# A change to a kernel

A Trainium2 kernel in Tile for eight cores. Each change is traced through the code before it is run; then its result is given, and at the end why.

## The inputs

From the reference program:

~~~python
kernel_name = 'mk_xattn_ffn_d1_seqx_r8_46d296'
~~~

The reference program's inputs, by name, type and shape, before any split over the cores:

~~~text
x: bfloat16 [4, 256, 128]
ctx_1024: bfloat16 [4, 1601, 128]
L0_xattn_Wq: bfloat16 [128, 128]
L0_xattn_bq: bfloat16 [128]
L0_xattn_Wk: bfloat16 [128, 128]
L0_xattn_bk: bfloat16 [128]
L0_xattn_Wv: bfloat16 [128, 128]
L0_xattn_bv: bfloat16 [128]
L0_ffn_router_weight: bfloat16 [8, 128]
L0_ffn_router_bias: bfloat16 [8]
L0_ffn_gate_up_proj: bfloat16 [8, 128, 512]
L0_ffn_gate_up_bias: bfloat16 [8, 512]
L0_ffn_down_proj: bfloat16 [8, 256, 128]
L0_ffn_down_bias: bfloat16 [8, 128]
~~~

## The kernel

This version passes the check below.

~~~python
import math
import concourse.bass as bass
from concourse import mybir
from concourse.masks import make_identity
from concourse.replica_groups import get_cc_xor_peer_info
BF = mybir.dt.bfloat16
F32 = mybir.dt.float32
ALU = mybir.AluOpType
ACT = mybir.ActivationFunctionType
AX = mybir.AxisListType
ET = mybir.EngineType
P = 128
NK = 1601
NB = 13
TAIL = NK - 12 * P
NA = 7
WA = NA * P
WB = NK - WA
E = 8
SCALE = 1.0 / (128.0 ** 0.5)
ALPHA = 1.702
LIMIT = 7.0
CAP = LIMIT / (1.0 + math.exp(-ALPHA * LIMIT))
def input_shard_spec():
    return {
        "x": (("core_a", "core_b"), "hbm", None),
        "ctx_1024": (("core_a", "core_b"), None, None),
    }
def perm(ap):
    return ap.rearrange("p (q t) -> p t q", t=2)
def kernel(tc, ins, outs):
    nc = tc.nc
    ins = {k: v.ap() if hasattr(v, "ap") and callable(v.ap) else v[:] for k, v in ins.items()}
    out = outs[0][:]
    out_v = out.rearrange("b (q t) d -> q b (t d)", t=2)
    with (
        tc.sbuf_pool(name="sb", bufs=1) as sb,
        tc.tile_pool(name="wk", bufs=2) as wk,
        tc.psum_pool(name="pa", bufs=1) as pa,
    ):
        every = sb.tile([P, 4, 2, P], BF, name="every")
        mine = sb.tile([P, P], BF, name="mine")
        engines = {ET.PE, ET.Activation, ET.DVE, ET.Pool, ET.SP}
        with tc.manual_schedule(engines=engines):
            t = loads(tc, nc, ins, sb, every)
        with tc.collective(
            replica_groups=[list(range(8))], shared_outs=[every[:]], sems=1
        ) as cc:
            (recv,) = cc.sems
            with tc.manual_schedule(engines=engines):
                body(tc, nc, t, sb, wk, pa, mine)
            for arm in tc.SwitchCoreId([ET.Pool], n=128):
                rank = arm.logical % 8
                base = arm.logical - rank
                if rank == 0:
                    inc = 2 * sum(
                        bin(get_cc_xor_peer_info(base + r, r).peer_dma_mask).count("1")
                        for r in range(1, 8)
                    )
                    cc.wait_entry_barrier(synchronizes=[every[:]])
                    for t in range(2):
                        nc.gpsimd.tensor_copy(
                            every[0:64, 0, t, :], mine[64 * t : 64 * t + 64, :]
                        )
                    cc.wait_inc(recv, inc, acquire=[every[:]])
                else:
                    info = get_cc_xor_peer_info(arm.logical, rank)
                    b, h = rank // 2, rank % 2
                    for t in range(2):
                        cc.remote_dma(
                            every[64 * h : 64 * h + 64, b, t, :],
                            mine[64 * t : 64 * t + 64, :],
                            remote_sem=recv,
                            pid=info.peer_pid,
                            routing_id=info.peer_routing_id,
                            dma_engine_mask=info.peer_dma_mask,
                        )
            nc.sync.dma_start(out=out_v, in_=every[:].rearrange("p b t d -> p b (t d)"))
class T:
    pass
def loads(tc, nc, ins, sb, every):
    t = T()
    def mk(name, shape, dt=BF):
        x = sb.tile(list(shape), dt, name=name)
        setattr(t, name, x)
        return x
    xt = mk("xt", (P, P))
    xp = mk("xp", (P, P))
    wq = mk("wq", (P, P))
    wkk = mk("wkk", (P, P))
    wv = mk("wv", (P, P))
    cx = [mk(f"cx{i}", (P, 4, P)) for i in range(3)]
    cxt = mk("cxt", (P, P))
    bk = mk("bk", (P, 1))
    bq = mk("bq", (P, 1))
    bvb = mk("bvb", (P, P))
    rw = mk("rw", (8, P))
    rbb = mk("rbb", (P, 8))
    gu = mk("gu", (P, E, 512))
    gub = mk("gub", (P, 256))
    dn = mk("dn", (P, E, 2, P))
    dnb = mk("dnb", (P, E, P))
    ident = mk("ident", (P, P))
    ctx = ins["ctx_1024"][0]
    cv = ctx[0 : 12 * P, :].rearrange("(p j) d -> p j d", j=12)
    xv = ins["x"][0].rearrange("(p t) d -> t p d", t=2)
    nc.gpsimd.dma_start(out=wkk[:], in_=ins["L0_xattn_Wk"])
    nc.sync.dma_start(out=xt[:], in_=ins["x"][0])
    nc.sync.dma_start(out=wq[:], in_=ins["L0_xattn_Wq"])
    nc.scalar.preload_act_table_set("natural_log_exp_and_others")
    for i in range(3):
        nc.sync.dma_start(out=cx[i][:], in_=cv[:, 4 * i : 4 * i + 4, :])
    nc.sync.dma_start(out=cxt[0:TAIL, :], in_=ctx[12 * P : NK, :])
    nc.sync.dma_start(out=wv[:], in_=ins["L0_xattn_Wv"])
    zero = mk("zero", (P, 512))
    nc.vector.memset(zero[:], 0.0)
    nc.vector.memset(ident[:], 0.0)
    nc.vector.memset(gub[:], 0.0)
    nc.vector.memset(gub[32:33, :], 1.0)
    epst = mk("epst", (P, 1), F32)
    nc.vector.memset(epst[:], 1e-5)
    vv = mk("vv", (P, NB, P + 1))
    nc.vector.memset(vv[:, :, P : P + 1], 1.0)
    ecst = mk("ecst", (P, 1), F32)
    nc.vector.memset(ecst[:], 2.718281828459045)
    sel8 = mk("sel8", (P, 8), F32)
    nc.vector.memset(sel8[:], 3.0e38)
    nc.vector.memset(dnb[:], 0.0)
    nc.gpsimd.affine_select(
        out=ident[:],
        in_=ident[:],
        compare_op=ALU.not_equal,
        fill=1.0,
        base=0,
        pattern=[[-1, P]],
        channel_multiplier=1,
    )
    with nc.allow_non_contiguous_dma(reason="bias columns"):
        nc.gpsimd.dma_start(out=bq[:], in_=ins["L0_xattn_bq"].rearrange("(p o) -> p o", o=1))
        nc.gpsimd.dma_start(out=bk[:], in_=ins["L0_xattn_bk"].rearrange("(p o) -> p o", o=1))
    nc.gpsimd.dma_start(
        out=bvb[:],
        in_=ins["L0_xattn_bv"].rearrange("(o d) -> o d", o=1).to_broadcast([P, P]),
    )
    nc.gpsimd.dma_start(
        out=rbb[:],
        in_=ins["L0_ffn_router_bias"].rearrange("(o d) -> o d", o=1).to_broadcast([P, 8]),
    )
    nc.gpsimd.memset(every[:], 0.0)
    nc.sync.dma_start(out=xp[0:64, :], in_=xv[0])
    nc.sync.dma_start(out=xp[64:128, :], in_=xv[1])
    nc.sync.dma_start(out=rw[:], in_=ins["L0_ffn_router_weight"])
    nc.sync.dma_start(
        out=gub[0:16, :], in_=ins["L0_ffn_gate_up_bias"].rearrange("e (s n) -> (e s) n", n=256)
    )
    nc.sync.dma_start(
        out=dnb[0:1, :, :], in_=ins["L0_ffn_down_bias"].rearrange("(o e) h -> o e h", o=1)
    )
    nc.sync.dma_start(out=gu[:], in_=ins["L0_ffn_gate_up_proj"].rearrange("e h n -> h e n"))
    nc.sync.dma_start(
        out=dn[:],
        in_=ins["L0_ffn_down_proj"].rearrange("e (i c) h -> i e c h", c=2),
    )
    pr = mk("pr", (P, NB * P))
    nc.gpsimd.memset(pr[:, NK:], 0.0)
    mk("pid", (P, P))
    mk("sel", (P, 16))
    return t
def ln_stats(nc, wk, epst, xin, after_stats=lambda: None, one_step=False):
    st = wk.tile([P, 6], F32, name="st")
    mv = wk.tile([P, 2], F32, name="mv")
    rs = wk.tile([P, 1], F32, name="rs")
    nc.vector.bn_stats(out=st[:], in_=xin)
    after_stats()
    nc.vector.bn_aggr(out=mv[:], in_=st[:])
    if one_step:
        nc.scalar.activation(rs[:], mv[:, 1:2], ACT.Abs_reciprocal_sqrt, bias=epst)
    else:
        nc.scalar.activation(rs[:], mv[:, 1:2], ACT.Ln, bias=epst)
        nc.scalar.activation(rs[:], rs[:], ACT.Exp, scale=-0.5)
    return mv, rs
def body(tc, nc, t, sb, wk, pa, mine):
    z, el, rl, l_ps, rwT = attention(tc, nc, t, sb, wk, pa)
    experts(tc, nc, t, sb, wk, pa, mine, z, el, rl, l_ps, rwT)
def bank(pool, name, dt=F32, shape=(P, 512), tag="a", bufs=3):
    return pool.tile(list(shape), dt, name=name, tag=tag, bufs=bufs)
def attention(tc, nc, t, sb, wk, pa):
    ident = t.ident
    vv, cx, zero = t.vv, (t.cx0, t.cx1, t.cx2), t.zero
    def col(name):
        return sb.tile([P, 1], F32, name=name)
    def warm(dst, n, w=P):
        for _ in range(n):
            nc.tensor.matmul(dst[:, 0:w], lhsT=zero[:, 0:P], rhs=zero[:, 0:w], start=True, stop=True)
    rwT = sb.tile([P, 8], BF, name="rwT")
    with tc.psum_pool(name="pe", bufs=1) as pe:
        dmy = pe.tile([P, 512], F32, name="dmy", tag="d")
        t0b = pe.tile([P, 1024], BF, name="t0b")
        t1 = pe.tile([P, 1024], BF, name="t1")
        t2 = pe.tile([P, 1024], BF, name="t2")
        cxT = sb.tile([P, NK], BF, name="cxT")
        def ctx_T(i, tt, lo=0, hi=4):
            for j in range(lo, hi):
                nc.tensor.transpose(tt[:, j * P : (j + 1) * P], cx[i][:, j, :], ident[:])
            if i == 2 and hi == 4:
                nc.tensor.transpose(
                    tt[:, 512 : 512 + TAIL], t.cxt[0:TAIL, :], ident[0:TAIL, 0:TAIL]
                )
        def ctx_E(eng, i, tt, lo=0, hi=None):
            hi = hi or (512 if i < 2 else 512 + TAIL)
            eng(cxT[:, 512 * i + lo : 512 * i + hi], tt[:, lo:hi])
        def v_block(k0, k1):
            v_ps = bank(pa, f"v_ps{k0}", F32, (P, 4, P))
            n = TAIL if k0 == 12 else P
            m = k1 - k0
            for k in range(k0, k1):
                nc.tensor.matmul(
                    v_ps[0:n, k - k0, :],
                    lhsT=cxT[:, k * P : k * P + n],
                    rhs=t.wv[:],
                    start=True,
                    stop=True,
                )
            return lambda: nc.scalar.copy(vv[0:n, k0:k1, 0:P], v_ps[0:n, 0:m, :])
        mv1, rs1 = ln_stats(nc, wk, t.epst[:], t.xt[:])
        warm(dmy, 5, 512)
        wq_ps = bank(pa, "wq_ps", BF)
        wk_ps = bank(pa, "wk_ps", BF)
        nc.tensor.transpose(wq_ps[:, 0:P], t.wq[:], ident[:])
        nc.tensor.transpose(wk_ps[:, 0:P], t.wkk[:], ident[:])
        wqT = sb.tile([P, P], BF, name="wqT")
        wkT = sb.tile([P, P], BF, name="wkT")
        nc.scalar.copy(wqT[:], wq_ps[:, 0:P])
        nc.vector.tensor_copy(wkT[:], wk_ps[:, 0:P])
        xn = sb.tile([P, P], BF, name="xn")
        nc.vector.tensor_scalar(xn[:], t.xt[:], mv1[:, 0:1], rs1[:], ALU.subtract, ALU.mult)
        q_ps = bank(pa, "q_ps", tag="o", bufs=1)
        warm(q_ps, 2)
        t0a = pe.tile([P, 1024], BF, name="t0a", tag="d")
        ctx_T(0, t0a, 0, 2)
        m_ps = bank(pa, "m_ps")
        nc.tensor.matmul(m_ps[:, 0:P], lhsT=wqT[:], rhs=wkT[:], start=True, stop=True)
        mg = sb.tile([P, P], BF, name="mg")
        nc.scalar.mul(mg[:], m_ps[:, 0:P], SCALE)
        ctx_E(nc.vector.tensor_copy, 0, t0a, 0, 256)
        ctx_T(0, t0b, 2, 3)
        xn_ps = bank(pa, "xn_ps", BF)
        nc.tensor.transpose(xn_ps[:, 0:P], xn[:], ident[:])
        ctx_T(0, t0b, 3, 4)
        xnT = sb.tile([P, P], BF, name="xnT")
        nc.vector.tensor_copy(xnT[:], xn_ps[:, 0:P])
        ctx_E(nc.vector.tensor_copy, 0, t0b, 256, 512)
        ctx_T(1, t1, 0, 2)
        mb_ps = pe.tile([P, 512], F32, name="mb_ps", tag="d")
        nc.tensor.matmul(mb_ps[:, 0:1], lhsT=wkT[:], rhs=t.bq[:], start=True, stop=True)
        b2 = col("b2")
        nc.tensor.matmul(mb_ps[:, 1:2], lhsT=wqT[:], rhs=t.bk[:], start=True, stop=True)
        nc.vector.tensor_scalar(b2[:], mb_ps[:, 0:1], SCALE, None, ALU.mult)
        g = sb.tile([P, 1], BF, name="g")
        nc.vector.tensor_scalar(g[:], mb_ps[:, 1:2], SCALE, None, ALU.mult)
        ctx_T(1, t1, 2, 4)
        ctx_E(nc.scalar.copy, 1, t1)
        nc.tensor.matmul(q_ps[:, 0:P], lhsT=mg[:], rhs=xnT[:], start=True, stop=True)
        qT = sb.tile([P, P], BF, name="qT")
        nc.vector.tensor_tensor(
            out=qT[:], in0=q_ps[:, 0:P], in1=b2[:].to_broadcast([P, P]), op=ALU.add
        )
        bqs = sb.tile([P, 1], BF, name="bqs")
        nc.scalar.mul(bqs[:], t.bq[:], SCALE)
        ctx_T(2, t2)
        ctx_E(nc.vector.tensor_copy, 2, t2)
        v_block(0, 2)()
    cp, cm = col("cp"), col("cm")
    pid = t.pid
    with tc.psum_pool(name="ps", bufs=1, reuse_waits="tile") as ps:
        s_a = ps.tile([P, 1024], F32, name="s_a", tag="s", bufs=2)
        s_b = ps.tile([P, 1024], F32, name="s_b", tag="s", bufs=2)
        def score(tt, o, lo, hi):
            nc.tensor.matmul(
                tt[:, o : o + hi - lo], lhsT=qT[:], rhs=cxT[:, lo:hi], start=True, stop=True
            )
        score(s_a, 0, 0, 512)
        score(s_a, 512, 512, WA)
        nc.tensor.matmul(q_ps[:, 256:257], lhsT=xnT[:], rhs=g[:], start=True, stop=False)
        nc.tensor.matmul(
            q_ps[:, 256:257], lhsT=bqs[:].to_broadcast([P, P]), rhs=t.bk[:], start=False, stop=True
        )
        nc.scalar.activation(cp[:], q_ps[:, 256:257], ACT.Copy, bias=100.0)
        nc.scalar.activation(cm[:], q_ps[:, 256:257], ACT.Copy, bias=-100.0)
        v_block(2, 4)()
        v_block(4, 8)()
        score(s_b, 0, WA, WA + 512)
        score(s_b, 512, WA + 512, NK)
        nmA, negA = col("nmA"), col("negA")
        seen = sb.tile([P, 2], F32, name="seen")
        nc.vector.tensor_reduce(out=nmA[:], in_=s_a[:, 0:WA], axis=AX.X, op=ALU.max, negate=True)
        nc.vector.tensor_copy(seen[:, 0:1], cm[:])
        nc.vector.tensor_scalar(negA[:], nmA[:], cp[:], cm[:], ALU.min, ALU.max)
        v_block(8, 12)()
        v_block(12, 13)()
        xb = sb.tile([P, P], F32, name="xb")
        nc.gpsimd.tensor_tensor(out=xb[:], in0=t.xp[:], in1=t.bvb[:], op=ALU.add)
        nc.gpsimd.tensor_copy(pid[:].rearrange("p (t q) -> p t q", t=2), perm(ident[:]))
        pr = t.pr
        lowA, low, fA = col("lowA"), col("low"), col("fA")
        nc.scalar.activation(pr[:, 0:512], s_a[:, 0:512], ACT.Exp, bias=negA[:])
        def pool_exp(dst, a, b):
            nc.gpsimd.tensor_tensor(out=dst[:], in0=a[:], in1=b[:], op=ALU.subtract)
            nc.gpsimd.tensor_tensor(out=dst[:], in0=t.ecst[:], in1=dst[:], op=ALU.pow)
        pool_exp(lowA, negA, cp)
        nc.scalar.activation(pr[:, 512:WA], s_a[:, 512:WA], ACT.Exp, bias=negA[:])
        nmB, negm = col("nmB"), col("negm")
        nc.vector.tensor_reduce(out=nmB[:], in_=s_b[:, 0:WB], axis=AX.X, op=ALU.max, negate=True)
        nc.vector.tensor_scalar(negm[:], nmB[:], negA[:], cm[:], ALU.min, ALU.max)
        pT = sb.tile([P, NB, P], BF, name="pT")
        p_ps = {}
        def clampP(lo, hi, lw):
            nc.vector.tensor_scalar(pr[:, lo:hi], pr[:, lo:hi], 1.0, lw[:], ALU.min, ALU.max)
        def p_T(a, b, idt, tt=None):
            if tt is None:
                tt = bank(pa, f"p_ps{a}", BF, (P, 4, P))
            p_ps[a] = tt
            for j in range(a, b):
                nc.tensor.transpose(tt[:, j - a, :], pr[:, j * P : j * P + P], idt[:])
        def p_E(eng, a, b):
            eng(pT[:, a:b, :], p_ps[a][:, 0 : b - a, :])
        o_ps = bank(pa, "o_ps", tag="o", bufs=1)
        oA_ps = ps.tile([P, 1024], F32, name="oA_ps", tag="s", bufs=2)
        def o_mm(a, b, dst, start, stop):
            for j in range(a, b):
                n = P if j < 12 else TAIL
                nc.tensor.matmul(
                    dst[:, 0 : P + 1],
                    lhsT=pT[0:n, j, :],
                    rhs=vv[0:n, j, :],
                    start=(start and j == a),
                    stop=(stop and j == b - 1),
                )
        clampP(0, 512, lowA)
        warm(o_ps[:, 256:384], 10)
        p_T(0, 2, ident)
        p_T(2, 4, ident)
        pool_exp(low, negm, cp)
        pool_exp(fA, negm, negA)
        clampP(512, WA, lowA)
        p_T(4, NA, ident)
        nc.scalar.activation(pr[:, WA:NK], s_b[:, 0:WB], ACT.Exp, bias=negm[:])
        dfA = sb.tile([P, P], BF, name="dfA")
        nc.gpsimd.tensor_tensor(
            out=dfA[:], in0=pid[:], in1=fA[:].to_broadcast([P, P]), op=ALU.mult
        )
        nc.tensor.matmul(
            oA_ps[:, 512:520], lhsT=t.rw[:], rhs=ident[0:8, 0:8], start=True, stop=True
        )
        p_E(nc.vector.tensor_copy, 0, 2)
        nc.vector.tensor_copy(seen[:, 1:2], low[:])
        clampP(WA, WA + 512, low)
        clampP(WA + 512, NK, low)
        p_E(nc.scalar.copy, 2, 4)
        p_E(nc.scalar.copy, 4, NA)
        o_mm(0, 2, oA_ps, True, False)
        o_mm(2, 4, oA_ps, False, False)
        p_T(7, 9, pid)
        p_T(9, 11, pid)
        pl = ps.tile([P, 16, P], BF, name="pl", tag="s", bufs=2)
        p_T(11, 13, pid, pl)
        o_mm(4, NA, oA_ps, False, True)
        p_E(nc.vector.tensor_copy, 7, 9)
        p_E(nc.scalar.copy, 9, 11)
        p_E(nc.vector.tensor_copy, 11, 13)
        oa = sb.tile([P, P + 1], BF, name="oa")
        nc.scalar.copy(oa[:], oA_ps[:, 0 : P + 1])
        nc.scalar.copy(rwT[:], oA_ps[:, 512:520])
        nc.scalar.preload_act_table_set("abs_reciprocal_sqrt_and_small")
        o_mm(7, 9, o_ps, True, False)
        jk = bank(pa, "jk")
        nc.tensor.matmul(jk[:, 0:1], lhsT=dfA[:], rhs=t.zero[:, 0:1], start=True, stop=True)
        o_mm(9, 11, o_ps, False, False)
        o_mm(11, 13, o_ps, False, False)
        nc.tensor.matmul(o_ps[:, 0 : P + 1], lhsT=dfA[:], rhs=oa[:], start=False, stop=True)
        z = sb.tile([P, P], F32, name="z")
        el = col("el")
        l_ps = o_ps[:, P : P + 1]
        nc.vector.scalar_tensor_tensor(
            z[:], xb[:], l_ps, o_ps[:, 0:P], ALU.mult, ALU.add
        )
        rl = col("rl")
        nc.vector.tensor_scalar(el[:], l_ps, l_ps, 1e-5, ALU.mult, ALU.mult)
    return z, el, rl, l_ps, rwT
def experts(tc, nc, t, sb, wk, pa, mine, z, el, rl, l_ps, rwT):
    ident, gu, gub, dn, dnb, sel = t.ident, t.gu, t.gub, t.dn, t.dnb, t.sel
    nc.gpsimd.tensor_copy(sel[:], ident[:, 0:16])
    nc.gpsimd.memset(sel[32:33, :].rearrange("p (e s) -> p e s", s=2)[:, :, 1:2], 1.0)
    mv2, rs2 = ln_stats(nc, wk, el[:], z[:], one_step=True, after_stats=lambda: nc.vector.reciprocal(rl[:], l_ps))
    zc = sb.tile([P, P], BF, name="zc")
    nc.vector.tensor_scalar(zc[:], z[:], mv2[:, 0:1], None, ALU.subtract)
    x2 = sb.tile([P, P], F32, name="x2")
    nc.gpsimd.tensor_tensor(out=x2[:], in0=z[:], in1=rl[:].to_broadcast([P, P]), op=ALU.mult)
    nc.scalar.preload_act_table_set("silu_and_others")
    hn = sb.tile([P, P], BF, name="hn")
    nc.vector.tensor_scalar(hn[:], zc[:], rs2[:], None, ALU.mult)
    with tc.psum_pool(name="pm", bufs=1, reuse_waits="tile") as pm:
        G, U = {}, {}
        G0 = []
        def gate0_bias():
            G0.append(pm.tile([P, 2, P], F32, name="G", tag="G", bufs=2))
            G0.append(bank(pa, "G0b", F32, (P, 2, P)))
            for k in range(2):
                for c in range(2):
                    nc.tensor.matmul(
                        G0[k][:, c, :],
                        lhsT=gub[:].rearrange("p (i c) -> p c i", c=2)[:, c, :],
                        rhs=sel[:, 2 * k : 2 * k + 1].to_broadcast([P, P]),
                        start=(c == 0),
                        stop=False,
                        skip_group_check=True,
                    )
        def gate0_mm():
            for k in range(2):
                w = gu[:, k, 0:256].rearrange("p (i c) -> p c i", c=2)
                for c in range(2):
                    nc.tensor.matmul(
                        G0[k][:, c, :],
                        lhsT=w[:, c, :],
                        rhs=hT[:],
                        start=False,
                        stop=(c == 1),
                        skip_group_check=True,
                    )
        def gu_bias(g, half):
            tile_of, tag = ((G, "G"), (U, "U"))[half]
            gt = tile_of[g] = pm.tile([P, 2, 2, P], F32, name=tag, tag=tag, bufs=2)
            for c in range(2):
                nc.tensor.matmul(
                    gt[:, :, c, :],
                    lhsT=gub[:].rearrange("p (i c) -> p c i", c=2)[:, c, :],
                    rhs=sel[:]
                    .rearrange("p (e s) -> p s e", s=2)[:, half, 2 * g : 2 * g + 2]
                    .unsqueeze(2)
                    .to_broadcast([P, 2, P]),
                    start=(c == 0),
                    stop=False,
                    skip_group_check=True,
                )
        def gu_mm(g, half):
            gt = (G, U)[half][g]
            for k in range(2):
                w = gu[:, 2 * g + k, 256 * half : 256 * half + 256].rearrange(
                    "p (i c) -> p c i", c=2
                )
                for c in range(2):
                    nc.tensor.matmul(
                        gt[:, k, c, :],
                        lhsT=w[:, c, :],
                        rhs=hT[:],
                        start=False,
                        stop=(k == 1 and c == 1),
                        skip_group_check=True,
                    )
        acc_ps = bank(pa, "acc_ps", tag="o", bufs=1)
        hT_ps = bank(pa, "hT_ps", BF)
        gate0_bias()
        gu_bias(0, 1)
        gu_bias(1, 0)
        gu_bias(1, 1)
        for _ in range(8):
            nc.tensor.matmul(
                acc_ps[:, 384:512], lhsT=t.zero[:, 0:P], rhs=t.zero[:, 0:P], start=True, stop=True
            )
        nc.tensor.transpose(hT_ps[:, 0:P], hn[:], ident[:])
        hT = sb.tile([P, P], BF, name="hT")
        nc.vector.tensor_copy(hT[:], hT_ps[:, 0:P])
        lg_ps = bank(pa, "lg_ps")
        nc.tensor.matmul(lg_ps[:, 0:8], lhsT=hT[:], rhs=rwT[:], start=True, stop=True)
        gate0_mm()
        gu_mm(0, 1)
        gu_mm(1, 0)
        gu_mm(1, 1)
        wr = sb.tile([P, 8], F32, name="wr")
        wrb = sb.tile([P, 8], BF, name="wrb")
        lg = sb.tile([P, 8], F32, name="lg")
        top = sb.tile([P, 8], F32, name="top")
        mk = sb.tile([P, 8], F32, name="mk")
        zz = sb.tile([P, 8], F32, name="zz")
        ez = sb.tile([P, 8], F32, name="ez")
        ezm = sb.tile([P, 8], F32, name="ezm")
        se = sb.tile([P, 1], F32, name="se")
        rse = sb.tile([P, 1], F32, name="rse")
        th = sb.tile([P, 8], F32, name="th")
        om = sb.tile([P, 8], F32, name="om")
        op = sb.tile([P, 8], F32, name="op")
        rom = sb.tile([P, 8], F32, name="rom")
        def router_a():
            nc.vector.tensor_tensor(lg[:], lg_ps[:, 0:8], t.rbb[:], ALU.add)
            nc.vector.max(top[:], lg[:])
            nc.vector.tensor_scalar(zz[:], lg[:], top[:, 0:1], None, ALU.subtract)
            nc.gpsimd.tensor_copy(t.sel8[:, 0:2], top[:, 0:2])
        def router_b():
            nc.scalar.activation(th[:], zz[:], ACT.Tanh, scale=0.5)
            nc.gpsimd.tensor_scalar(om[:], th[:], -1.0, 1.0, ALU.mult, ALU.add)
            nc.gpsimd.tensor_scalar(op[:], th[:], 1.0, None, ALU.add)
        def router_m():
            nc.vector.match_replace(mk[:], t.sel8[:], lg[:], 3.2e38)
            nc.gpsimd.tensor_scalar(mk[:], mk[:], 3.1e38, None, ALU.is_ge)
        def router_c():
            nc.vector.reciprocal(rom[:], om[:])
            nc.gpsimd.tensor_tensor(out=ez[:], in0=op[:], in1=rom[:], op=ALU.mult)
            nc.gpsimd.tensor_tensor(out=ezm[:], in0=ez[:], in1=mk[:], op=ALU.mult)
        def router_d():
            nc.vector.tensor_reduce(out=se[:], in_=ez[:], axis=AX.X, op=ALU.add)
        def router_e():
            nc.vector.reciprocal(rse[:], se[:])
        def router_f():
            nc.vector.tensor_scalar(wrb[:], ezm[:], rse[:], None, ALU.mult)
            nc.vector.tensor_scalar(wr[:], ezm[:], rse[:], None, ALU.mult)
        sg, up, y = {}, {}, {}
        def silu(g):
            sg[g] = wk.tile([P, 2, 2, P], BF, name="sg", bufs=4)
            if g == 0:
                for k in range(2):
                    nc.scalar.activation(sg[g][:, k, :, :], G0[k][:, 0:2, :], ACT.Silu, scale=ALPHA)
            else:
                nc.scalar.activation(sg[g][:], G[g][:], ACT.Silu, scale=ALPHA)
        def upcopy(g):
            up[g] = wk.tile([P, 2, 2, P], BF, name="up", bufs=4)
            nc.scalar.copy(up[g][:], U[g][:])
        def upclip(g):
            src = up.get(g)
            if src is None:
                up[g] = wk.tile([P, 2, 2, P], BF, name="up", bufs=4)
                src = U[g]
            nc.vector.tensor_scalar(up[g][:], src[:], LIMIT + 1, 1 - LIMIT, ALU.min, ALU.max)
        def glu(g):
            nc.vector.tensor_scalar(sg[g][:], sg[g][:], ALPHA * CAP, 1.0 / ALPHA, ALU.min, ALU.mult)
        def act(g, eng=nc.vector):
            eng.tensor_tensor(out=up[g][:], in0=up[g][:], in1=sg[g][:], op=ALU.mult)
        def down(g, dst=None, ks=(0, 1)):
            if dst is None:
                if g == 2:
                    y[g] = pm.tile([P, 4, P], F32, name="y2", tag="G", bufs=2)
                else:
                    y[g] = bank(pa, f"y{g}", F32, (P, 4, P))
            if dst is None:
                nc.tensor.matmul(
                    y[g][:, 0:2, :],
                    lhsT=ident[:, 0:1].to_broadcast([P, P]),
                    rhs=dnb[:, 2 * g : 2 * g + 2, :],
                    start=True,
                    stop=False,
                    skip_group_check=True,
                )
            for k in ks:
                for c in range(2):
                    nc.tensor.matmul(
                        y[g][:, k, :] if dst is None else dst,
                        lhsT=up[g][:, k, c, :],
                        rhs=dn[:, 2 * g + k, c, :],
                        start=False,
                        stop=(c == 1 and k == 1),
                        skip_group_check=True,
                    )
        ys = sb.tile([P, 6, P], BF, name="ys")
        dw = sb.tile([P, 6, P], BF, name="dw")
        def diag_w(a, b):
            nc.gpsimd.tensor_tensor(
                out=dw[:, a:b, :],
                in0=ident[:].unsqueeze(1).to_broadcast([P, b - a, P]),
                in1=wr[:, a:b].unsqueeze(2).to_broadcast([P, b - a, P]),
                op=ALU.mult,
            )
        def y_evac(g):
            nc.scalar.copy(ys[:, 2 * g : 2 * g + 2, :], y[g][:, 0:2, :])
        def add_y(g):
            for e in (2 * g, 2 * g + 1):
                nc.tensor.matmul(
                    acc_ps[:, 0:P],
                    lhsT=dw[:, e, :],
                    rhs=ys[:, e, :],
                    start=False,
                    stop=False,
                    skip_group_check=True,
                )
        wb = sb.tile([P, 2, P], BF, name="wb")
        def spread():
            w_ps = bank(pa, "w_ps", F32, (P, 4, P))
            for k in range(2):
                nc.tensor.matmul(
                    w_ps[:, k, :],
                    lhsT=wrb[:, 6 + k : 7 + k].to_broadcast([P, P]),
                    rhs=ident[:],
                    start=True,
                    stop=True,
                )
            return w_ps
        def down_bias():
            for k in range(2):
                nc.tensor.matmul(
                    acc_ps[:, 0:P],
                    lhsT=wb[:, k, :],
                    rhs=dnb[:, 6 + k, :],
                    start=(k == 0),
                    stop=False,
                    skip_group_check=True,
                )
        silu(0)
        router_a()
        router_b()
        upclip(0)
        router_m()
        silu(1)
        upcopy(1)
        router_c()
        glu(0)
        act(0, nc.gpsimd)
        glu(1)
        for g in (2, 3):
            for half in range(2):
                gu_bias(g, half)
                gu_mm(g, half)
        silu(2)
        upclip(1)
        router_d()
        act(1)
        router_e()
        upcopy(2)
        glu(2)
        router_f()
        diag_w(0, 4)
        silu(3)
        upclip(2)
        upcopy(3)
        down(1)
        w_ps = spread()
        down(0)
        nc.scalar.copy(wb[:], w_ps[:, 0:2, :])
        glu(3)
        act(2)
        diag_w(4, 6)
        y_evac(1)
        y_evac(0)
        down(2)
        down_bias()
        upclip(3)
        def weigh(k):
            nc.vector.tensor_tensor(
                sg[3][:, k, :, :],
                sg[3][:, k, :, :],
                wb[:, k, :].unsqueeze(1).to_broadcast([P, 2, P]),
                ALU.mult,
            )
        def act3(k):
            nc.vector.tensor_tensor(
                out=up[3][:, k, :, :], in0=up[3][:, k, :, :], in1=sg[3][:, k, :, :], op=ALU.mult
            )
        weigh(0)
        weigh(1)
        add_y(1)
        add_y(0)
        act3(0)
        y_evac(2)
        act3(1)
        down(3, acc_ps[:, 0:P], (0,))
        add_y(2)
        down(3, acc_ps[:, 0:P], (1,))
        nc.vector.tensor_tensor(mine[:], acc_ps[:, 0:P], x2[:], ALU.add)
~~~

## The check

Each version is built for the chip and then run in the instruction-level simulator with its race detector on. The run must end, and the outputs must be finite and agree with the reference within bounds. A version can fail by a data race, a semaphore race, a deadlock, NaN or inf, wrong values, a read of memory that it has not written, or a refusal by the build. The simulator fills memory that was never written with NaN and refuses most reads of bytes that still belong to an earlier tile. Tile gives a tile its slot at its first write; tiles of one tag take their slots in the order in which the code first writes them, while other ready work may be reordered; a deadlock over slots is found when the kernel is built.

## Change 1, to the kernel above

~~~diff
--- before.py
+++ after.py
@@ -169,7 +169,7 @@
 def ln_stats(nc, wk, epst, xin, after_stats=lambda: None, one_step=False):
     st = wk.tile([P, 6], F32, name="st")
     mv = wk.tile([P, 2], F32, name="mv")
-    rs = wk.tile([P, 1], F32, name="rs")
+    rs = wk.tile([P, 1], BF if one_step else F32, name="rs")
     nc.vector.bn_stats(out=st[:], in_=xin)
     after_stats()
     nc.vector.bn_aggr(out=mv[:], in_=st[:])
@@ -397,8 +397,6 @@
     x2 = sb.tile([P, P], F32, name="x2")
     nc.gpsimd.tensor_tensor(out=x2[:], in0=z[:], in1=rl[:].to_broadcast([P, P]), op=ALU.mult)
     nc.scalar.preload_act_table_set("silu_and_others")
-    hn = sb.tile([P, P], BF, name="hn")
-    nc.vector.tensor_scalar(hn[:], zc[:], rs2[:], None, ALU.mult)
     with tc.psum_pool(name="pm", bufs=1, reuse_waits="tile") as pm:
         G, U = {}, {}
         G0 = []
@@ -463,13 +461,16 @@
         gu_bias(0, 1)
         gu_bias(1, 0)
         gu_bias(1, 1)
-        for _ in range(8):
+        for _ in range(5):
             nc.tensor.matmul(
                 acc_ps[:, 384:512], lhsT=t.zero[:, 0:P], rhs=t.zero[:, 0:P], start=True, stop=True
             )
-        nc.tensor.transpose(hT_ps[:, 0:P], hn[:], ident[:])
+        nc.tensor.transpose(hT_ps[:, 0:P], zc[:], ident[:])
+        nc.tensor.transpose(hT_ps[:, P : 2 * P], rs2[:].to_broadcast([P, P]), ident[:])
         hT = sb.tile([P, P], BF, name="hT")
-        nc.vector.tensor_copy(hT[:], hT_ps[:, 0:P])
+        nc.vector.tensor_tensor(
+            out=hT[:], in0=hT_ps[:, 0:P], in1=hT_ps[:, P : 2 * P], op=ALU.mult
+        )
         lg_ps = bank(pa, "lg_ps")
         nc.tensor.matmul(lg_ps[:, 0:8], lhsT=hT[:], rhs=rwT[:], start=True, stop=True)
         gate0_mm()
~~~

### Trace

1. The diff, in order.
 - `ln_stats`: `rs` becomes bf16 when `one_step` is set. Pool `wk`, tag `rs`, shape [128, 1].
 - `experts`: the tile `hn` in `sb` and its `tensor_scalar` from `zc` and `rs2` go.
 - The warm loop into `acc_ps[:, 384:512]` runs 5 times, not 8.
 - The transpose into `hT_ps[:, 0:P]` now reads `zc`. A second transpose writes `hT_ps[:, P : 2 * P]` from `rs2[:].to_broadcast([P, P])`.
 - `hT` is now written by a `tensor_tensor` multiply of the two halves of `hT_ps`, in place of a `tensor_copy`.

2. Hunk one, dtype and slots. `ln_stats` is called twice. The first call, in `attention`, leaves `one_step=False`, so `rs1` stays F32, 4 bytes per partition, and its `Ln` and `Exp` steps are unaltered. The second call passes `one_step=True`, so `rs2` is BF, 2 bytes. The tag has `bufs=2` and its size is the larger of the two tiles. Two first writes into two slots need no release. The `Abs_reciprocal_sqrt` activation writes to SBUF, so the rule of 4-byte writes into PSUM is not touched. This place closes.

3. Who still reads `rs2`? The old reader was the scalar operand of `hn`, which is removed. The new reader is only the second transpose. The line `nc.scalar.activation(rs[:], mv[:, 1:2], ACT.Abs_reciprocal_sqrt, bias=epst)` writes all 128 partitions before that read. Tile tracks this ScalarE-to-TensorE edge, because the body of `experts` uses ordinary tiles. bf16 keeps 8 significant bits, a relative rounding of at most about 1/256. The old `hn` had the same class of rounding on its output, so the tolerance is unlikely to be spent there.

4. Removed `hn`. Its remaining name uses: the old transpose read `hn[:]`, and the new one reads `zc[:]`. No other line names `hn`. `zc` is BF [128, 128], written by `nc.vector.tensor_scalar(zc[:], z[:], mv2[:, 0:1], None, ALU.subtract)`, before the transpose. With the removed instruction goes the wait on `rs2` on VectorE. The dependence on `rs2` now sits on the second transpose, so nothing is lost.

5. The warm loop. Iterations 0 to 4 each write `acc_ps` columns 384 to 511 with `start=True`. Does the smaller count leave unwritten data for a reader? The accumulator is read at `acc_ps[:, 0:P]`, and those columns begin with `down_bias`, `start=(k == 0)`. Its first matmul clears the bits of the bank. The loop count only alters how long the PE stays busy. Closed.

6. The transposes. `hT_ps = bank(pa, "hT_ps", BF)` has shape [128, 512] in bf16, 1024 bytes per partition, half of a bank. Half one covers columns 0 to 127, bytes 0 to 255; half two covers columns 128 to 255, bytes 256 to 511. Both are in bounds, with even length and 4-byte starts. The Trainium skill's PSUM page says a PE transpose of 2-byte elements clears the bank's bits but not its data, overwrites, and never accumulates. So the second does not harm the first. The tile's dtype equals both input dtypes, BF.

7. Is the mathematics right? The first gives `hT_ps[d, r] = zc[r, d]`. The broadcast input is `rs2[r]` in every column c, so its transpose gives `hT_ps[c, r] = rs2[r]` in every partition c. The product at (d, r) is `zc[r, d] * rs2[r]`, which equals the old `hn` transposed. As an intention this is right, and the stride-0 operand is a read along the free dimension. The layout gives no fault.

8. The multiply. The line reads `out=hT[:], in0=hT_ps[:, 0:P], in1=hT_ps[:, P : 2 * P], op=ALU.mult`. `out` is SBUF bf16, legal. `in0` is in PSUM, and `in1` is in PSUM as well. Both are full tensor operands of shape [128, 128], not [P, 1] pointer scalars. Is a VectorE instruction allowed two tensor inputs from PSUM? The Trainium skill's PSUM page says that at most one tensor input may come from PSUM; with two, the chip reads the second as zeros and gives no error. Pointer scalars are exempt, but `in1` is not one. The named exempt pairs of match instructions do not include `tensor_tensor`.

9. Do other lines of the kernel show whether this form is avoided? `z` is made with `xb[:]` from SBUF, `l_ps` as a [P, 1] scalar and `o_ps[:, 0:P]` as the only PSUM tensor. `router_a` adds `lg_ps` to `t.rbb` in SBUF. The `qT` addition takes `q_ps` with `b2` in SBUF. `weigh` takes `wb`, copied out of `w_ps` by `nc.scalar.copy(wb[:], w_ps[:, 0:2, :])`, and the last line pairs `acc_ps` with `x2` in SBUF. So every other tensor pair has one PSUM operand at most, and the new line is the only one with two.

10. The consequence with values, should the instruction be accepted and behave as on silicon: `in1` reads 0 for all 128 by 128 elements, so `hT` is 0. Then `lg_ps` is 0, the router sees only `rbb`, and gate and up see only `gub` through `sel`. The outputs would be finite but unrelated to the token. That is a wrong-value failure for all rows. The printed lines do not show whether the builder tests the memory of both operands.

11. Remaining places. Tag `a` with 3 bufs: `G0b`, `hT_ps`, `lg_ps` are first written in the same order as before, and `hT_ps` is released after the multiply as it was after the copy. No new wait cycle forms. Between the PE transposes and the VectorE read Tile serializes the bank within one tensor, so no collision arises. `mine` and the remote writes are not touched.

12. Weighing. Dtype, bounds, slot order and bank order all close. One fault stands, met on every schedule: the multiply with two PSUM tensor inputs. It breaks a hardware operand rule that can be seen statically from the operands at build time, so a refusal comes first if the builder tests it; otherwise the second factor reads as zero and the values are wrong. The forecast is a refusal by the build, with wrong values as the second candidate.

Verdict before the run: the build refuses it (chance of passing: 12 in 100).

### Result

The version was refused by the build.

~~~text
AssertionError: tensor_tensor: in0 and in1 cannot both be in PSUM; an instruction reads at most one non-scalar input from PSUM (copy one to SBUF first)
~~~

## Trying a fix

Steps 8 and 9 found this fault. The message's in0 and in1 are `hT_ps[:, 0:P]` and `hT_ps[:, P : 2 * P]` of the new `tensor_tensor`, the only such pair printed. The repair copies the centred half to SBUF, since it does not need `rs2`.

~~~diff
--- before.py
+++ after.py
@@ -467,8 +467,10 @@
             )
         nc.tensor.transpose(hT_ps[:, 0:P], zc[:], ident[:])
+        zcT = sb.tile([P, P], BF, name="zcT")
+        nc.vector.tensor_copy(zcT[:], hT_ps[:, 0:P])
         nc.tensor.transpose(hT_ps[:, P : 2 * P], rs2[:].to_broadcast([P, P]), ident[:])
         hT = sb.tile([P, P], BF, name="hT")
         nc.vector.tensor_tensor(
-            out=hT[:], in0=hT_ps[:, 0:P], in1=hT_ps[:, P : 2 * P], op=ALU.mult
+            out=hT[:], in0=zcT[:], in1=hT_ps[:, P : 2 * P], op=ALU.mult
         )
         lg_ps = bank(pa, "lg_ps")
~~~

The multiply now has one PSUM input, and the copy of bf16 values into `zcT` is exact. `zcT` takes the 256 bytes per partition that `hn` gave up. The second transpose leaves the data of the first half alone and follows the copy on the same tile, with no cycle. What remains is a broadcast operand in a transpose and the bf16 rounding of `rs2`, which could move a near tie in the router. Both risks look small. Chance of passing: 87 in 100.

The patched version passed the check.

The pass confirms that one copy to SBUF satisfies the operand rule; the patched version was not run on a chip. The patch cures the fault and keeps the late scaling. The second transpose now follows a read of the same tile, and VectorE has one more instruction than in change 1. Copying the `rs2` half instead would also leave one PSUM input. The five warm matmuls were not tested alone.

## Why change 1 failed

The exempt pairs of match instructions apart, a VectorE instruction may take at most one tensor input from PSUM, and [P, 1] pointer scalars do not count. The rule is in the message and in the Trainium skill's page on PSUM. Before the change these lines kept it: `hn` was scaled in SBUF with `rs2[:]` as such a scalar, and `tensor_copy` read PSUM once. Once transposed, the scale varies along the free dimension and needs a full operand.

On a chip. The build refuses this version, so no program exists and nothing reaches a chip.

The trace in hindsight. The forecast was right. Step 8 decided it. One side remark is false: step 10 says that with `hT` at 0 the outputs would be "unrelated to the token". The last line still adds `x2`, made from `z` and `rl` without `hT`, so the token's residual would survive and only the expert part would lose its dependence on the token. The forecast does not rest on it.

The result settles the doubt left in steps 10 and 12: the builder does test the memory of both operands, for `tensor_tensor`. The fallback of step 10, finite wrong values, is not run.

The patched version keeps the bf16 `rs2` and its broadcast transpose, and it passed. So the view in step 3 that the rounding is tolerable holds within the bounds of this check, and no race on `rs2` was reported. The layout argument of step 7 agrees with the correct values.

To carry over. When a change moves a per-row scale past a transpose, list the memory of every tensor input of the VectorE instruction that combines the results: a factor that was a [P, 1] scalar in SBUF may have become a second full tensor in PSUM, where only one such input is allowed.
